# Earlier publication of the early expert table, reordered last-group routing on the vector engine, tighter scatter pacing, and extra tensor-engine warm-up before the expert tiles

A Trainium2 kernel in raw Bass, reviewed for correctness before it was run.

## The reference

~~~python
import numpy as np
import jax
import jax.numpy as jnp
def _softmax(x, axis=-1):
    return jax.nn.softmax(x, axis=axis)
def _gelu(x):
    return jax.nn.gelu(x, approximate=True)
def _silu(x):
    return jax.nn.silu(x)
def _sigmoid(x):
    return jax.nn.sigmoid(x)
def _layernorm(x, axis=-1, eps=1e-05):
    m = jnp.mean(x, axis=axis, keepdims=True)
    v = jnp.var(x, axis=axis, keepdims=True)
    return (x - m) / jnp.sqrt(v + eps)
def _scatter_add(tgt, idx, src, axis=0):
    return tgt.at[idx].add(src)
def _segment_sum(src, seg, n):
    return jax.ops.segment_sum(src, seg, n)
kernel_name = 'mk_flamingo_gated_d1_seqx_r8_4a3878'
def setup_inputs(seed: int=0):
    np.random.seed(seed)
    _w = jnp.asarray
    def _rec_inputs():
        import jax
        import jax.numpy as jnp
        _rk = jax.random.key(seed)
        x = -0.0002928 + 1 * jax.random.normal(jax.random.fold_in(_rk, 1), (16, 128, 128), jnp.float32)
        _lenS = 128 - jax.random.randint(jax.random.fold_in(_rk, 7), (16,), 0, max(1, 128 // 4) + 1, jnp.int32)
        _lenS2 = 128 - jax.random.randint(jax.random.fold_in(_rk, 8), (16,), 0, max(1, 128 // 4) + 1, jnp.int32)
        _ctx_1024P = jax.random.normal(jax.random.fold_in(_rk, 11), (16, 16, 128), jnp.float32)
        _ctx_1024c = jax.random.dirichlet(jax.random.fold_in(_rk, 511), 0.3 * jnp.ones((16,), jnp.float32), (16, 128))
        _ctx_1024t = jnp.einsum('bsk,bkd->bsd', _ctx_1024c, _ctx_1024P)
        _ctx_1024t = _ctx_1024t * jax.lax.rsqrt(jnp.mean(jnp.square(_ctx_1024t)) + 1e-12) * 0.953939
        ctx_1024 = -1.39393e-06 + 0.999914 * (_ctx_1024t + 0.3 * jax.random.normal(jax.random.fold_in(_rk, 611), (16, 128, 128), jnp.float32))
        _g = jax.random.normal(jax.random.fold_in(_rk, 9001), (2, 1), jnp.float32)
        _g = jnp.sign(_g) * jnp.maximum(jnp.abs(_g), 1.0) + (_g == 0) * 1.0
        g_xattn = _g[0]
        g_ffn = _g[1]
        return (x, ctx_1024, g_xattn, g_ffn)
    x, ctx_1024, g_xattn, g_ffn = _rec_inputs()
    def _L0_xattn_setup():
        import jax, jax.numpy as jnp
        import numpy as np
        D = 128
        H = 16
        HD = D // H
        SCALE = float(np.sqrt(HD))
        key = jax.random.key(seed)
        ks = jax.random.split(key, 12)
        B, T = (2, 256)
        std = 1.0 / np.sqrt(D)
        return {'query': jax.random.normal(ks[0], (B, T, D), jnp.float32), 'key_': jax.random.normal(ks[1], (B, T, D), jnp.float32), 'value': jax.random.normal(ks[2], (B, T, D), jnp.float32), 'Wq': jax.random.normal(ks[3], (D, D), jnp.float32) * std, 'bq': jax.random.normal(ks[4], (D,), jnp.float32) * std, 'Wk': jax.random.normal(ks[5], (D, D), jnp.float32) * std, 'bk': jax.random.normal(ks[6], (D,), jnp.float32) * std, 'Wv': jax.random.normal(ks[7], (D, D), jnp.float32) * std, 'bv': jax.random.normal(ks[8], (D,), jnp.float32) * std, 'Wo': jax.random.normal(ks[9], (D, D), jnp.float32) * std, 'bo': jax.random.normal(ks[10], (D,), jnp.float32) * std}
    _L0_xattn_all = _L0_xattn_setup()
    _L0_xattn_in = {k: v for k, v in _L0_xattn_all.items() if k in ('Wq', 'bq', 'Wk', 'bk', 'Wv', 'bv', 'Wo', 'bo')}
    del _L0_xattn_all
    def _L0_ffn_setup():
        import jax, jax.numpy as jnp
        import numpy as np
        B, S, D, E, K = (4, 256, 128, 8, 2)
        H = 4 * D
        key = jax.random.key(seed)
        ks = jax.random.split(key, 4)
        sc = lambda n: 1.0 / np.sqrt(n)
        return {'x': jax.random.normal(ks[0], (B, S, D), jnp.float32), 'gate_w': jax.random.normal(ks[1], (D, E), jnp.float32) * sc(D), 'gate_b': jnp.zeros((E,), jnp.float32), 'w1': jax.random.normal(ks[2], (E, D, H), jnp.float32) * sc(D), 'b1': jnp.zeros((E, H), jnp.float32), 'w2': jax.random.normal(ks[3], (E, H, D), jnp.float32) * sc(H), 'b2': jnp.zeros((E, D), jnp.float32)}
    _L0_ffn_all = _L0_ffn_setup()
    _L0_ffn_in = {k: v for k, v in _L0_ffn_all.items() if k in ('gate_w', 'gate_b', 'w1', 'b1', 'w2', 'b2')}
    del _L0_ffn_all
    return {'x': x, 'ctx_1024': ctx_1024, 'g_xattn': g_xattn, 'g_ffn': g_ffn, 'L0_xattn_Wq': _L0_xattn_in['Wq'], 'L0_xattn_bq': _L0_xattn_in['bq'], 'L0_xattn_Wk': _L0_xattn_in['Wk'], 'L0_xattn_bk': _L0_xattn_in['bk'], 'L0_xattn_Wv': _L0_xattn_in['Wv'], 'L0_xattn_bv': _L0_xattn_in['bv'], 'L0_xattn_Wo': _L0_xattn_in['Wo'], 'L0_xattn_bo': _L0_xattn_in['bo'], 'L0_ffn_gate_w': _L0_ffn_in['gate_w'], 'L0_ffn_gate_b': _L0_ffn_in['gate_b'], 'L0_ffn_w1': _L0_ffn_in['w1'], 'L0_ffn_b1': _L0_ffn_in['b1'], 'L0_ffn_w2': _L0_ffn_in['w2'], 'L0_ffn_b2': _L0_ffn_in['b2']}
def reference(x, ctx_1024, g_xattn, g_ffn, L0_xattn_Wq, L0_xattn_bq, L0_xattn_Wk, L0_xattn_bk, L0_xattn_Wv, L0_xattn_bv, L0_xattn_Wo, L0_xattn_bo, L0_ffn_gate_w, L0_ffn_gate_b, L0_ffn_w1, L0_ffn_b1, L0_ffn_w2, L0_ffn_b2):
    import jax
    import jax.numpy as jnp
    def _L0_xattn_ref(query, key_, value, Wq, bq, Wk, bk, Wv, bv, Wo, bo):
        import jax, jax.numpy as jnp
        import numpy as np
        D = 128
        H = 16
        HD = D // H
        SCALE = float(np.sqrt(HD))
        B, Tq, _ = query.shape
        Q = (query @ Wq.T + bq).reshape(B, Tq, H, HD).transpose(0, 2, 1, 3)
        K = (key_ @ Wk.T + bk).reshape(B, -1, H, HD).transpose(0, 2, 1, 3)
        V = (value @ Wv.T + bv).reshape(B, -1, H, HD).transpose(0, 2, 1, 3)
        scores = jnp.einsum('bhqd,bhkd->bhqk', Q, K) / SCALE
        attn = jax.nn.softmax(scores, axis=-1)
        ctx = jnp.einsum('bhqk,bhkd->bhqd', attn, V)
        ctx = ctx.transpose(0, 2, 1, 3).reshape(B, Tq, D)
        return ctx @ Wo.T + bo
    def _L0_ffn_ref(x, gate_w, gate_b, w1, b1, w2, b2):
        import jax, jax.numpy as jnp
        import numpy as np
        B, S, D, E, K = (4, 256, 128, 8, 2)
        H = 4 * D
        Bx, Sx, Dx = x.shape
        n_exp = w1.shape[0]
        logits = jnp.einsum('bsd,de->bse', x, gate_w) + gate_b
        scores = jax.nn.softmax(logits, axis=-1)
        topk_s, topk_i = jax.lax.top_k(scores, K)
        onehot = jax.nn.one_hot(topk_i, n_exp, dtype=scores.dtype)
        dispatch = jnp.einsum('bske,bsk->bse', onehot, topk_s)
        xf = x.reshape(-1, Dx)
        wf = dispatch.reshape(-1, n_exp)
        out = jnp.zeros_like(xf)
        for i in range(n_exp):
            wi = wf[:, i:i + 1]
            h = jax.nn.relu(xf * wi @ w1[i] + b1[i])
            y = h @ w2[i] + b2[i]
            out = jnp.where(wi > 0, y, out)
        return out.reshape(Bx, Sx, Dx)
    x = x + jnp.tanh(g_xattn[0]) * _L0_xattn_ref(_layernorm(x, axis=-1), ctx_1024, ctx_1024, L0_xattn_Wq, L0_xattn_bq, L0_xattn_Wk, L0_xattn_bk, L0_xattn_Wv, L0_xattn_bv, L0_xattn_Wo, L0_xattn_bo)
    x = x + jnp.tanh(g_ffn[0]) * _L0_ffn_ref(_layernorm(x, axis=-1), L0_ffn_gate_w, L0_ffn_gate_b, L0_ffn_w1, L0_ffn_b1, L0_ffn_w2, L0_ffn_b2)
    return x
_drawn_inputs = setup_inputs
def setup_inputs(seed=0):
    import zlib
    import numpy as np
    out = dict(_drawn_inputs(seed))
    spreads = {'L0_ffn_gate_b': (0.0, 0.1), 'L0_ffn_b1': (0.0, 0.1), 'L0_ffn_b2': (0.0, 0.1)}
    factors = {}
    for name, (base, spread) in spreads.items():
        noise = np.random.default_rng([zlib.crc32(name.encode()), seed]).standard_normal(out[name].shape)
        drawn = base * np.exp(spread * noise) if base else spread * noise
        out[name] = jnp.asarray(drawn.astype(out[name].dtype))
    for name, factor in factors.items():
        out[name] = (out[name] * factor).astype(out[name].dtype)
    return out
~~~

## The kernel before

This version passed the check below.

Parts that the change does not touch are left out, as marked.

~~~python
import numpy as np
import concourse.bass as bass
from concourse import mybir
from contextlib import ExitStack
SEQS, QLEN, D = 16, 128, 128
HEADS, HD = 16, 8
EXPERTS, HID = 8, 512
TOKENS = SEQS * QLEN
P = 128
CHUNK = 4
CT = CHUNK * QLEN
CHUNKS = SEQS // CHUNK
PAIRS = HEADS // 2
TERMS = 6
SLOTS = 8
HALVES = 2
ROWS = 64
RING = 2
NPART = 3
VW = HD + 1
VZ = 2 * VW
HC = HID // P
CAP = TOKENS + P
TILES = TOKENS // P + EXPERTS - 1
XW = D + EXPERTS
RW = 144
SCALE_AT, SHIFT_AT, TOKEN_AT = XW, XW + 1, XW + 2
WROW = HID + HC * D + HC
WARM = 10
EPS = 1e-5
EXP_LEAST = -87.33654475
GROUP = CHUNK
GROUPS = SEQS // GROUP
EARLY = -(-((SEQS - GROUP) * QLEN - EXPERTS * (P - 1)) // P)
LATE = TILES - EARLY
FIRST_PACK = (("wk", D), ("bk", 1), ("wq", D), ("bq", 1), ("ident", P), ("bv", 1))
VALUE_PACK = (("wv", D),)
LATE_PACK = (("wo", D), ("wog", EXPERTS), ("gate_w", EXPERTS), ("centre", P), ("wo_rows", D), ("bo_col", 1),
             ("expert_no", EXPERTS), ("region", EXPERTS), ("upto", EXPERTS * EXPERTS), ("tiles_no", TILES),
             ("token_no", SEQS), ("row_no", 1), ("spare", RW))
HALF_PACK = (("identb", P), ("before", P))
ROW_PACK = (("bo", D), ("bog", EXPERTS), ("gate_b", EXPERTS), ("gates", 2))
TERM_PARTS = {"q": (0, 1, 2, 0, 1, 0), "k": (0, 0, 0, 1, 1, 2)}
def build(nc, io):
    fp32, bf16 = mybir.dt.float32, mybir.dt.bfloat16
    i32, u32 = mybir.dt.int32, mybir.dt.uint32
    ALU, ACT, AX = mybir.AluOpType, mybir.ActivationFunctionType, mybir.AxisListType
    ds = bass.ds
    rows_dram = nc.dram_tensor("rows_dram", [EXPERTS * CAP + P, RW], fp32, kind="Internal").ap()
    with ExitStack() as ctx:
        def sb(name, shape, dt=fp32):
            return ctx.enter_context(nc.sbuf_tensor(name, shape, dt))
        def sem(name):
            return ctx.enter_context(nc.semaphore(name))
# ... lines 55 to 101 left out
        E3 = [P, SEQS, EXPERTS]
        logit, top, shifted, escore, hit = (sb(n, E3) for n in ("logit", "top", "shifted", "escore", "hit"))
        found = sb("found", E3, u32)
        chosenb = [sb(f"chosenb{g}", [P, GROUP + 1, EXPERTS], bf16) for g in range(GROUPS)]
        apart, lead, pickno, esum, erec, w_a, w_b, weight, place = (
            sb(n, [P, SEQS]) for n in ("apart", "lead", "pickno", "esum", "erec", "w_a", "w_b", "weight", "place"))
# ... lines 108 to 112 left out
        past = sb("past", [P, LATE, EXPERTS])
        tile_e, tile_r, tile_at, tile_end = (sb(n, [P, LATE]) for n in ("tile_e", "tile_r", "tile_at", "tile_end"))
        bases, limit, limit_step = sb("bases", [P, GROUPS, EXPERTS]), sb("limit", [P, EXPERTS + 1]), sb("limit_step", [P, EXPERTS])
        again, token = (sb(n, [P, TILES], i32) for n in ("again", "token"))
        past_limit = sb("past_limit", [P, LATE, EXPERTS])
        first_at = sb("first_at", [P, 1])
        tab = sb("tab", [1, 2 * TILES], i32)
        R, LOADS, FETCH = 6, 12, 4
        FLYING, HELD = 2, 3
# ... lines 122 to 135 left out
        pairs = [ctx.enter_context(nc.psum_tensor(f"pair{i}", [P, 2 * CT], fp32)) for i in range(3)]
        act_bank, dve_bank = (ctx.enter_context(nc.psum_tensor(f"bank{i}", [P, CT], fp32)) for i in (6, 7))
# ... lines 138 to 144 left out
        gate_x = dve_bank[:, 392:392 + CHUNK * EXPERTS]
        ranks = dve_bank[:, 424:424 + (GROUP + 1) * EXPERTS].rearrange("p (t e) -> p t e", e=EXPERTS)
        s_first, s_wv, s_row, s_half, s_late, s_b2 = (
            sem(f"{n}_loaded") for n in ("first_pack", "value_pack", "row_pack", "half_pack", "late_pack", "b2_rows"))
# ... lines 149 to 160 left out
        s_v, s_vc = sem("v_projected"), sem("v_ready")
        s_gwp, s_gwc, s_gox, s_wog = (sem(n) for n in ("gate_centred", "gwc_ready", "gate_products_ready", "wog_ready"))
        s_xgp, s_xg, s_xb = sem("x_gate_products_ready"), sem("x_gate_ready"), sem("x_plus_bias_ready")
        s_pool, s_chain = sem("pool_own_order"), sem("dve_own_order")
        s_s1, s_mx, s_nm, s_mt, s_mtc = (sem(n) for n in (
            "score_halves_ready", "maxima_halves_taken", "max_split", "max_transposed", "max_copied"))
        s_mrow = [sem(f"max_rows_stored_{u}") for u in range(4)]
        s_s2, s_exp, s_pv, s_ot, s_ott = (sem(n) for n in (
            "shifted_halves_ready", "probs_halves_ready", "pv_done", "pv_evacuated", "pv_transposed"))
        s_rs, s_norm, s_ht, s_htc, s_wo, s_x1 = (sem(n) for n in (
            "sums_inverted", "heads_normalised", "heads_transposed", "headsT_ready", "output_projected", "x1_ready"))
        s_st2, s_ag2, s_veps2, s_rstd2 = (sem(n) for n in ("x1_stats_ready", "x1_moments_ready", "x1_veps_ready", "x1_rstd_ready"))
        s_shift, s_gexp, s_oh, s_rank, s_routed = (sem(n) for n in (
            "gate_logits_shifted", "gate_exp_ready", "choice_ready", "ranks_ready", "row_places_ready"))
        s_scat, s_scat_last = [sem(f"first_rows_scattered_{u}") for u in range(FLYING)], sem("last_rows_scattered")
        s_base = sem("next_group_bases_ready")
        s_token = sem("tokens_found")
        s_again = sem("rows_read_again_marked")
        s_taba, s_tabb = sem("early_table_ready"), sem("late_table_ready")
        s_tile = [sem(f"tile_loaded_{u}") for u in range(LOADS)]
        s_out = [sem(f"results_stored_{u}") for u in range(FLYING)]
        s_xb2_early = sem("early_rows_with_b2_ready")
        s_wexp, s_b2g, s_w1 = sem("expert_weights_loaded"), sem("b2_gated"), sem("w1_in_place")
        s_z, s_tt, s_ttc, s_up, s_ra, s_rv, s_down, s_xb2, s_res = (sem(n) for n in (
            "rows_scaled", "rows_transposed", "rowsT_ready", "hidden_ready", "relu_by_act", "relu_by_dve",
            "expert_out_ready", "rows_with_b2_ready", "result_ready"))
        class Order:
            def __init__(self, eng, s):
                self.eng, self.sem, self.n, self.at = eng, s, 0, {}
            def after(self, ins):
                self.mark(ins, None)
                self.eng.wait_ge(self.sem, self.n)
            def mark(self, ins, what):
                self.n += 1
                ins.then_inc(self.sem, 1)
                self.at[what] = self.n
            def need(self, what):
                self.eng.wait_ge(self.sem, self.at[what])
        def wait(eng, s, value):
# ... lines 200 to 207 left out
        ALL_STACK = 16 * TERMS
        LAG_MT, LAG_S2, LAG_PV, LAG_HT = 1, 3, 4, 5
        ACT_ROWS = 2
        FRONT_K, FRONT_Q, FRONT_G = {2: 2, 6: 3}, {3: 2, 7: 3}, {4: 2, 8: 3}
        ROUTE, PLACE = {9: 0, 13: 1}, {11: 0, 15: 1}
        def items(n):
            return [n - lag if 0 <= n - lag < SEQS else None for lag in (0, LAG_MT, LAG_S2, LAG_PV, LAG_HT)]
        def pair_uses():
            for n in range(SEQS):
                q, _, s, _, _ = items(n)
                for t in range(HALVES):
                    if s is not None:
                        yield "shifted", s, t
                    if q is not None:
                        yield "score", q, t
# ... lines 223 to 226 left out
        uses = list(pair_uses())
        home = {use: k % 3 for k, use in enumerate(uses)}
        ahead = {use: uses[k - 3] if k >= 3 else ("start", k, 0) for k, use in enumerate(uses)}
        for k, s in enumerate(range(SEQS - LAG_S2, SEQS)):
            for t, last in enumerate((("score", SEQS - 1, 0), ("shifted", SEQS - LAG_S2 - 1, 1))):
                home["shifted", s, t] = home[last]
                ahead["shifted", s, t] = ("shifted", s - 1, t) if k else last
        spare_pair = home["score", SEQS - 1, 1]
        assert sorted({home["shifted", SEQS - 1, 0], home["shifted", SEQS - 1, 1], spare_pair}) == [0, 1, 2]
        late_turned, late_projected = bank[2 * spare_pair], bank[2 * spare_pair + 1][:, 0:XW]
        late_sums = bank[2 * home["shifted", SEQS - 1, 0]][:, 0:HALVES * P].rearrange("p (t q) -> p t q", t=HALVES)
        late_ranks = bank[2 * home["shifted", SEQS - 1, 0] + 1][:, 0:(GROUP + 1) * EXPERTS].rearrange("p (t e) -> p t e", e=EXPERTS)
        last_turned = bank[2 * home["shifted", SEQS - 1, 1]][:, 0:HALVES * P]
        last_projected = bank[2 * home["shifted", SEQS - 1, 1] + 1][:, 0:XW]
        last_heads = bank[2 * home["shifted", SEQS - 1, 0]][:, 0:P]
        late_heads, late_max = late_turned[:, 0:P], late_turned[0:4 * PAIRS, P:P + P // 2].bitcast(bf16)
        def front_bank(n, c):
            if c < 2:
                return bank[{"k": (0, 3), "q": (2, 5)}[n][c]]
            return bank[2 * home[n, c, 0]]
        def turned_bank(c):
            return bank[(1, 4)[c]] if c < 2 else bank[2 * home["k", c, 0] + 1]
        def value_bank(c):
            return bank[6] if c < 2 else bank[2 * home["q", c, 0] + 1]
        def group(g):
            return slice(g * GROUP, (g + 1) * GROUP)
        def out_place(t):
            return bank[5 + (t - EARLY + 1) % 2][:, 0:D]
        block = ctx.enter_context(nc.Block())
        @block.sync
        def _(sp):
# ... lines 258 to 310 left out
            def first_row(t):
                return sp.value_load(tab[0:1, TILES + t:TILES + t + 1], min_val=0, max_val=EXPERTS * CAP)
            def load_tile(t, first):
                wait(sp, s_z, t - FETCH + 1)
                sp.dma_start(rows[t], rows_dram[ds(first, P), :]).then_inc(s_tile[t % LOADS], 16)
            sp.wait_ge(s_taba, 1)
            for u in range(FLYING):
                sp.wait_ge(s_scat[u], 16 * len(range(u, SEQS - GROUP, FLYING)))
            for t in range(EARLY):
                load_tile(t, first_row(t))
            sp.wait_ge(s_tabb, 1)
            held = [first_row(t) for t in range(EARLY, EARLY + HELD)]
            sp.wait_ge(s_spare, 32)
            sp.wait_ge(s_scat_last, 16 * GROUP)
            for t in range(EARLY, TILES):
                load_tile(t, held[t - EARLY] if t < EARLY + HELD else first_row(t))
# ... lines 327 to 329 left out
        def _(pool):
            order = Order(pool, s_pool)
            G = nc.gpsimd
# ... lines 333 to 354 left out
                    pool.wait_ge(s_stack[n][c - RING], ALL_STACK)
                order.after(G.tensor_copy(part[n][c % RING][:, 1, :], rest[n][c % RING][:, :]))
                G.tensor_tensor(part[n][c % RING][:, 2, :], rest[n][c % RING][:, :], part[n][c % RING][:, 1, :], ALU.subtract)\
                 .then_inc(s_low[n], 1)
            def add_bias(c):
                if c == 0:
                    pool.wait_ge(s_gates, 1)
                    pool.wait_ge(s_wog, 1)
                    order.after(G.tensor_tensor(box, box, gates[:, 0:1].to_broadcast([P, XW]), ALU.mult))
                pool.wait_ge(s_xg, c + 1)
                G.tensor_tensor(x[:, chunk(c), :], x[:, chunk(c), :], box.unsqueeze(1).to_broadcast([P, CHUNK, XW]), ALU.add)\
                 .then_inc(s_xb, 1)
            def powers2(g):
                pool.wait_ge(s_veps2, g + 1)
                G.tensor_tensor(rstd2[:, group(g)], veps2[:, group(g)], power[:, group(g)], ALU.pow).then_inc(s_rstd2, 1)
            def scatter(seqs):
                for t in seqs:
                    pool.wait_ge(s_routed, t // GROUP + 1)
                    if t < SEQS - 2 * GROUP:
                        wait(pool, s_scat[t % FLYING], 16 * (t // FLYING))
                    pool.indirect_dma_start(rows_dram, bass.IndirectOffsetOnAxis(ap=rowpos[:, t:t + 1], axis=0),
                                            routed[:, t, :], None).then_inc(s_scat[t % FLYING] if t < SEQS - GROUP else s_scat_last, 16)
            def split_max(n):
                pool.wait_ge(s_mx, HALVES * (n + 1))
                wait(pool, s_mt, n - 1)
                order.after(G.tensor_copy(nmax[n % 2][:, :, 0, :], smax[n % 2][:, :, :]))
                G.tensor_tensor(nmax[n % 2][:, :, 1, :], smax[n % 2][:, :, :], nmax[n % 2][:, :, 0, :], ALU.subtract)\
                 .then_inc(s_nm, 1)
            def gate_b2():
                pool.wait_ge(s_b2, 16)
                G.tensor_scalar(b2g[:, :, :].rearrange("p e d -> p (e d)"), b2g[:, :, :].rearrange("p e d -> p (e d)"),
                                gates[:, 1:2], 0.0, ALU.mult, ALU.add).then_inc(s_b2g, 1)
            powers(0)
            powers(1)
            normalise(1)
            lower_parts("k", 1)
            powers(2)
# ... lines 392 to 438 left out
            def add_b2(t):
                e = pool.value_load(tab[0:1, t:t + 1], min_val=0, max_val=EXPERTS - 1)
                pool.wait_ge(s_tile[t % LOADS], 16 * (t // LOADS + 1))
                G.tensor_tensor(result[t], rows[t][:, 0:D], b2g[:, ds(e, 1), :].rearrange("p a d -> p (a d)"), ALU.add)                 .then_inc(s_xb2_early, 1)
            pool.wait_ge(s_taba, 1)
            pool.wait_ge(s_b2g, 1)
            for t in range(EARLY):
# ... lines 446 to 456 left out
        def _(act):
            A = nc.scalar.activation
# ... lines 459 to 507 left out
            def exponent(s, t):
# ... lines 509 to 511 left out
                A(probs[s % 2][:, t].rearrange("p h g q -> p (h g q)"), pairs[home["shifted", s, t]][:, :], ACT.Exp,
                  scale=HD ** -0.5).then_inc(s_exp, 1)
            def gate_exp(g):
                act.wait_ge(s_shift, g + 1)
                A(escore[:, group(g), :], shifted[:, group(g), :], ACT.Exp).then_inc(s_gexp, 1)
            def copy_max(m, turned=max_turned):
                wait(act, s_mrow[m % 4], 16 * (m // 4))
# ... lines 519 to 527 left out
            for n in range(SEQS):
# ... lines 529 to 547 left out
                if n - 1 in ROUTE:
                    gate_exp(ROUTE[n - 1])
                if s is not None:
                    exponent(s, 1)
# ... lines 552 to 572 left out
            exponent(15, 1)
            gate_exp(2)
            act.wait_ge(s_pv, 15)
            copy_sums(14)
# ... lines 577 to 584 left out
            def copy_w1(t):
                e = act.value_load(tab[0:1, t:t + 1], min_val=0, max_val=EXPERTS - 1)
                A(w1cur[t % R], wexp[:, ds(e, 1), HC * D:WROW].rearrange("p a w -> p (a w)"), ACT.Copy).then_inc(s_w1, 1)
            def scale_rows(t):
                act.wait_ge(s_tile[t % LOADS], 16 * (t // LOADS + 1))
                wait(act, s_tt, t - R + 1)
                A(scaled[t % R], rows[t][:, 0:D], ACT.Identity, bias=rows[t][:, SHIFT_AT:SHIFT_AT + 1],
                  scale=rows[t][:, SCALE_AT:SCALE_AT + 1]).then_inc(s_z, 1)
            def turn_rows(t):
                act.wait_ge(s_tt, t + 1)
                wait(act, s_up, t - R + 1)
                A(rowsT[t % R], bank[0][:, 0:P], ACT.Copy).then_inc(s_ttc, 1)
            def relu(t):
                act.wait_ge(s_up, t + 1)
                wait(act, s_down, t - R + 1)
                for c in range(HC if t < EARLY else HC - 1):
                    ins = A(hidT[t % R][:, c, :], bank[1 + t % 2][:, c * P:(c + 1) * P], ACT.Relu,
                            bias=w1cur[t % R][:, HID + c:HID + c + 1])
                ins.then_inc(s_ra, 1)
            act.wait_ge(s_taba, 1)
            act.wait_ge(s_wexp, 16 * EXPERTS)
            for t in range(EARLY):
                copy_w1(t)
                if t == 2:
                    gate_exp(GROUPS - 1)
            scale_rows(0)
            for t in range(TILES + 1):
                if t + 1 < TILES and t + 1 != EARLY:
                    scale_rows(t + 1)
                if t < TILES:
                    turn_rows(t)
                if t > 0:
                    relu(t - 1)
                if t + 1 == EARLY:
                    scale_rows(t + 1)
        @block.vector
        def _(dve):
            order = Order(dve, s_chain)
            V = nc.vector
            V.memset(onesb[:, :], 1.0).then_inc(s_ones, 1)
            V.memset(qst[:, 0].rearrange("p g t -> p (g t)").bitcast(fp32), 0.0).then_inc(s_clear["q"], 1)
            for g in range(GROUPS):
                V.memset(chosenb[g][:, GROUP, :], 0.0)
            V.memset(done[:, EXPERTS:EXPERTS + 1], 0.0)
            V.memset(again[:, 0:EARLY], 0)
            V.memset(limit[:, EXPERTS:EXPERTS + 1], float(EXPERTS * CAP + P))
            V.memset(routed[:, :, SCALE_AT:RW], 0.0)
            def first_stats(c):
# ... lines 633 to 693 left out
            def second_veps(g):
                dve.wait_ge(s_ag2, GROUP * (g + 1))
                V.tensor_scalar(veps2[:, group(g)], mv2[:, group(g), 1], EPS, None, ALU.add).then_inc(s_veps2, 1)
            GE = [P, GROUP, EXPERTS]
# ... lines 698 to 709 left out
            def sort_logits(g):
# ... lines 711 to 713 left out
                order.mark(ins, "top")
            def shift_logits(g):
                of = group(g)
                order.need("top")
# ... lines 718 to 751 left out
            def invert_sums(g):
# ... lines 753 to 755 left out
                order.mark(V.tensor_tensor(weight[:, of], w_a[:, of], w_b[:, of], ALU.add), "weight")
            def weigh_rows(g):
                of = group(g)
                order.need("weight")
                order.mark(V.tensor_tensor(weight[:, of], weight[:, of], erec[:, of], ALU.mult), "weight")
            def scale_rows(g):
                of = group(g)
                order.need("weight")
                order.mark(V.tensor_tensor(routed[:, of, SCALE_AT], weight[:, of], rstd2[:, of], ALU.mult), "scale")
            def shift_rows(g):
                of = group(g)
                order.need("scale")
                V.scalar_tensor_tensor(out=routed[:, of, SHIFT_AT], in0=mv2[:, of, 0], scalar=-1.0, in1=routed[:, of, SCALE_AT],
                                       op0=ALU.mult, op1=ALU.mult)
            def base(g):
                return region if g == 0 else bases[:, g, :] if g < GROUPS else limit[:, 0:EXPERTS]
            def add_bases(g, ranks=ranks):
                of = group(g)
                order.mark(V.tensor_tensor(hit[:, of, :], ranks[:, 0:GROUP, :], all_rows(base(g)), ALU.add), "hit")
                V.tensor_tensor(base(g + 1), ranks[:, GROUP, :], base(g), ALU.add).then_inc(s_base, 1)
            def keep_chosen(g):
                of = group(g)
                order.need("hit")
                order.mark(V.tensor_tensor(hit[:, of, :], hit[:, of, :], chosenb[g][:, 0:GROUP, :], ALU.mult), "hit")
            def sum_places(g):
                of = group(g)
                order.need("hit")
                order.mark(V.reduce_sum(place[:, of], hit[:, of, :], axis=AX.X), "place")
            def round_places(g):
                of = group(g)
                order.need("place")
                V.tensor_copy(rowpos[:, of], place[:, of]).then_inc(s_routed, 1)
            E88 = [P, EXPERTS, EXPERTS]
            def find_ends(tiles, of_each):
# ... lines 790 to 792 left out
                order.after(V.tensor_tensor(past[:, 0:tiles, :], ends[:, :].unsqueeze(1).to_broadcast(shape),
                                            tiles_no[:, 0:tiles].unsqueeze(2).to_broadcast(shape), ALU.is_le))
                order.after(V.reduce_sum(tile_e[:, 0:tiles], past[:, 0:tiles, :], axis=AX.X))
            def sum_steps(tiles):
                shape = [P, tiles, EXPERTS]
# ... lines 798 to 802 left out
            early_past_ends = past[:, 0:EARLY, :]
            def count_early():
                dve.wait_ge(s_base, GROUPS - 1)
                order.mark(V.tensor_tensor(count_i[:, :], base(GROUPS - 1), region, ALU.subtract), "count")
            def whole_tiles():
                order.need("count")
                order.mark(V.tensor_scalar(count_i[:, :], count_i[:, :], 7, None, ALU.arith_shift_right), "count")
            def keep_whole():
                order.need("count")
                order.mark(V.tensor_copy(full[:, :], count_i[:, :]), "full")
            def strip_by_whole():
                order.need("full")
                order.mark(V.tensor_scalar(adjust[:, :], full[:, :], -float(P), float(CAP), ALU.mult, ALU.add), "adjust")
            def whole_up_to():
                order.mark(V.tensor_tensor(tab8[:, :, :], upto, full[:, :].unsqueeze(1).to_broadcast(E88), ALU.mult), "tab8")
            def early_ends():
                order.need("tab8")
                order.mark(V.reduce_sum(ends[:, :], tab8[:, :, :], axis=AX.X), "ends")
            def early_past():
                order.need("ends")
                order.mark(V.tensor_tensor(early_past_ends, ends[:, :].unsqueeze(1).to_broadcast(E5),
                                           tiles_no[:, 0:EARLY].unsqueeze(2).to_broadcast(E5), ALU.is_le), "past")
            def early_expert():
                order.need("past")
                order.mark(V.reduce_sum(tile_e[:, 0:EARLY], early_past_ends, axis=AX.X), "early_expert")
            def early_steps():
                order.need("early_expert")
                order.mark(V.tensor_tensor(early_past_ends, early_past_ends, adjust[:, :].unsqueeze(1).to_broadcast(E5), ALU.mult),
                           "steps")
            def early_experts_out():
                V.tensor_scalar(tab[:, 0:EARLY], tile_e[0:1, 0:EARLY], float(EXPERTS - 1), None, ALU.min)
            def early_rows():
                order.need("steps")
                order.mark(V.reduce_sum(tile_r[:, 0:EARLY], early_past_ends, axis=AX.X), "early_rows")
            def early_starts():
                order.mark(V.tensor_scalar(tile_at[:, 0:EARLY], tiles_no[:, 0:EARLY], float(P), float(P), ALU.mult, ALU.add),
                           "early_starts")
            def early_rows_out():
                order.need("early_rows")
                order.need("early_starts")
                V.tensor_tensor(tab[:, TILES:TILES + EARLY], tile_at[0:1, 0:EARLY], tile_r[0:1, 0:EARLY], ALU.add).then_inc(s_taba, 1)
            def early_done():
                order.after(V.tensor_tensor(behind[:, :], full[:, :], ends[:, :], ALU.subtract))
                order.after(V.tensor_scalar(behind[:, :], behind[:, :], float(EARLY), 0.0, ALU.add, ALU.max))
                order.after(V.tensor_tensor(done[:, 0:EXPERTS], behind[:, :], full[:, :], ALU.min))
                order.after(V.tensor_tensor(behind[:, :], done[:, 1:EXPERTS + 1], done[:, 0:EXPERTS], ALU.subtract))
                V.tensor_scalar(first_at[:, :], done[:, 0:1], float(P), float(P), ALU.mult, ALU.add)
            def late_table():
                dve.wait_ge(s_base, GROUPS)
                V.tensor_tensor(limit_step[:, :], limit[:, 1:EXPERTS + 1], limit[:, 0:EXPERTS], ALU.subtract)
                order.after(V.scalar_tensor_tensor(out=count_i[:, :], in0=limit[:, 0:EXPERTS], scalar=float(P - 1), in1=region,
                                                   op0=ALU.add, op1=ALU.subtract))
                order.after(V.tensor_scalar(count_i[:, :], count_i[:, :], 7, None, ALU.arith_shift_right))
                order.after(V.tensor_copy(left[:, :], count_i[:, :]))
                order.after(V.tensor_tensor(left[:, :], left[:, :], done[:, 0:EXPERTS], ALU.subtract))
                order.after(V.tensor_tensor(adjust[:, :], behind[:, :], left[:, :], ALU.subtract))
                order.after(V.tensor_scalar(adjust[:, :], adjust[:, :], float(P), float(CAP), ALU.mult, ALU.add))
                find_ends(LATE, left[:, :])
                sum_steps(LATE)
                order.after(V.tensor_scalar(tile_at[:, :], tiles_no[:, 0:LATE], float(P), first_at[:, 0:1], ALU.mult, ALU.add))
                order.after(V.tensor_tensor(tile_r[:, :], tile_at[:, :], tile_r[:, :], ALU.add))
                order.after(V.reduce_sum(tile_end[:, :], past_limit[:, :, :], axis=AX.X))
                order.after(V.tensor_scalar(tile_end[:, :], tile_end[:, :], limit[:, 0:1], -float(P), ALU.add, ALU.add))
                V.tensor_scalar(tab[:, EARLY:TILES], tile_e[0:1, :], float(EXPERTS - 1), None, ALU.min)
                V.tensor_tensor(tab[:, TILES + EARLY:2 * TILES], tile_r[0:1, :], tile_end[0:1, :], ALU.min).then_inc(s_tabb, 1)
                order.after(V.tensor_tensor(tile_at[:, :], tile_r[:, :], tile_end[:, :], ALU.subtract))
                V.tensor_scalar(again[:, EARLY:TILES], tile_at[:, :], row_no, float(TOKENS), ALU.is_gt, ALU.mult).then_inc(s_again, 1)
            def weighted_heads(v, out=pv_turned):
                turned = by_head(out)
# ... lines 872 to 881 left out
            for n in range(SEQS):
# ... lines 883 to 890 left out
                if g1 is not None:
                    shift_logits(g1)
                    find_experts(g1)
                if g2 is not None:
                    pick_later(g2)
                if g3 is not None:
                    keep_chosen(g3)
                    scale_rows(g3)
                if j >= 0 and g0 is None:
                    moments(j)
                if g2 is not None:
                    mark_choice(g2)
                if g3 is not None:
                    sum_places(g3)
                    shift_rows(g3)
                maxima(q, 1)
# ... lines 907 to 946 left out
                if g2 is not None:
                    add_bases(g2)
                    weigh_rows(g2)
            dve.wait_ge(s_ott, 12)
            dve.wait_ge(s_wo, 11)
            dve.wait_ge(s_rank, 2)
            weighted_heads(11)
            add_x(10)
            weigh_rows(1)
            add_bases(1)
            moments(10)
            scale_rows(1)
            keep_chosen(1)
            gather_moments(10)
            shift_rows(1)
            sum_places(1)
            round_places(1)
            dve.wait_ge(s_wo, 12)
# ... lines 965 to 972 left out
            sort_logits(2)
            shift_logits(2)
            find_experts(2)
            how_far_apart(2)
# ... lines 977 to 985 left out
            sum_scores(2)
            keep_chosen(2)
            invert_sums(2)
            sum_places(2)
            weigh_rows(2)
            moments(12)
            scale_rows(2)
            gather_moments(12)
            shift_rows(2)
            round_places(2)
            dve.wait_ge(s_ott, 15)
            weighted_heads(14)
            dve.wait_ge(s_ott, 16)
            weighted_heads(15, last_turned)
            dve.wait_ge(s_wo, 14)
            add_x(13, late_projected)
            moments(13)
            gather_moments(13)
            dve.wait_ge(s_wo, 15)
            add_x(14, last_projected)
            moments(14)
            gather_moments(14)
            dve.wait_ge(s_wo, 16)
            add_x(15, late_projected)
            moments(SEQS - 1)
            gather_moments(SEQS - 1)
            second_veps(GROUPS - 1)
            count_early()
            whole_tiles()
            keep_whole()
            strip_by_whole()
            whole_up_to()
            early_ends()
            scale_logits(GROUPS - 1)
            early_past()
            bias_logits(GROUPS - 1)
            early_expert()
            sort_logits(GROUPS - 1)
            early_steps()
            shift_logits(GROUPS - 1)
            early_experts_out()
            find_experts(GROUPS - 1)
            early_rows()
            early_starts()
            how_far_apart(GROUPS - 1)
            early_rows_out()
            take_lead(GROUPS - 1)
            pick_later(GROUPS - 1)
            mark_choice(GROUPS - 1)
            sum_scores(GROUPS - 1)
            invert_sums(GROUPS - 1)
            weigh_rows(GROUPS - 1)
            scale_rows(GROUPS - 1)
            dve.wait_ge(s_rank, GROUPS)
            add_bases(GROUPS - 1)
            shift_rows(GROUPS - 1)
            keep_chosen(GROUPS - 1)
            sum_places(GROUPS - 1)
            round_places(GROUPS - 1)
            early_done()
            late_table()
            def expert_of(t):
                return dve.value_load(tab[0:1, t:t + 1], min_val=0, max_val=EXPERTS - 1)
            def copy_w1(t, e):
                wait(dve, s_up, t - R + 1)
                wait(dve, s_ra, t - R + 1)
                V.tensor_copy(w1cur[t % R], wexp[:, ds(e, 1), HC * D:WROW].rearrange("p a w -> p (a w)")).then_inc(s_w1, 1)
            def add_b2(t, e):
                dve.wait_ge(s_b2g, 1)
                dve.wait_ge(s_tile[t % LOADS], 16 * (t // LOADS + 1))
                V.tensor_tensor(result[t], rows[t][:, 0:D], b2g[:, ds(e, 1), :].rearrange("p a d -> p (a d)"), ALU.add)\
                 .then_inc(s_xb2, 1)
            def relu(t):
                dve.wait_ge(s_up, t + 1)
                dve.wait_ge(s_w1, t + 1)
                c = HC - 1
                V.tensor_scalar(hidT[t % R][:, c, :], bank[3 + t % 2][:, 0:P], w1cur[t % R][:, HID + c:HID + c + 1], 0.0,
                                ALU.add, ALU.max).then_inc(s_rv, 1)
            def add_out(t):
# ... lines 1065 to 1069 left out
                V.scalar_tensor_tensor(out=result[t], in0=out_place(t), scalar=gates[:, 1:2], in1=result[t],
                                       op0=ALU.mult, op1=ALU.add).then_inc(s_res, 1)
            dve.wait_ge(s_tabb, 1)
            dve.wait_ge(s_w1, EARLY)
            AHEAD = 2
# ... lines 1075 to 1093 left out
        def _(pe):
            M, T = nc.tensor.matmul, nc.tensor.transpose
# ... lines 1096 to 1110 left out
            def gate_of_x(c, where):
                for b in range(CHUNK):
                    ins = M(where[:, b * EXPERTS:(b + 1) * EXPERTS], xnT[c % RING][:, tok(b)], gate_w, start=True, stop=True)
                return ins
            def keep_warm(times, where=bank[5]):
                for k in range(times):
                    M(where, onesb[:, :], onesb[:, 0:1].to_broadcast([P, CT]), start=True, stop=True)
# ... lines 1118 to 1293 left out
            pe.wait_ge(s_exp, HALVES * SEQS - 1)
            rank(2, late_ranks)
            turn_heads(13, late_heads)
            weigh_values(15, late_sums)
            turn_sums(14)
            pe.wait_ge(s_x1, 13)
            project_out(13, late_projected)
            turn_sums(15, last_turned)
            pe.wait_ge(s_htc, 14)
            turn_heads(14, late_heads)
            pe.wait_ge(s_ot, 16)
            turn_heads(15, last_heads)
            project_out(14, last_projected)
            pe.wait_ge(s_x1, 14)
            project_out(15, late_projected)
            pe.wait_ge(s_x1, SEQS)
            keep_warm(8, bank[2 * home["shifted", SEQS - 1, 0]])
            rank(GROUPS - 1)
            pe.wait_ge(s_wexp, 16 * EXPERTS)
            def turn_rows(t):
                pe.wait_ge(s_z, t + 1)
                wait(pe, s_ttc, t)
                T(bank[0][:, 0:P], scaled[t % R], ident).then_inc(s_tt, 1)
            def up(t):
                pe.wait_ge(s_ttc, t + 1)
                pe.wait_ge(s_w1, t + 1)
                wait(pe, s_ra, t - 1)
                wait(pe, s_rv, t - 1 - EARLY)
                for c in range(HC):
                    out = bank[1 + t % 2][:, c * P:(c + 1) * P] if t < EARLY or c < HC - 1 else bank[3 + t % 2][:, 0:P]
                    ins = M(out, w1cur[t % R][:, c * P:(c + 1) * P], rowsT[t % R], start=True, stop=True)
                ins.then_inc(s_up, 1)
            def down(t):
                if t == EARLY:
                    pe.wait_ge(s_tabb, 1)
                e = pe.value_load(tab[0:1, t:t + 1], min_val=0, max_val=EXPERTS - 1)
                wait(pe, s_res, t - 1)
                if t >= EARLY:
# ... lines 1332 to 1344 left out
def kernel(x, ctx_1024, g_xattn, g_ffn, L0_xattn_Wq, L0_xattn_bq, L0_xattn_Wk, L0_xattn_bk, L0_xattn_Wv, L0_xattn_bv,
# ... lines 1346 to 1360 left out
    values = {
# ... lines 1362 to 1368 left out
        "expert_no": np.tile(e.astype(f), (P, 1)), "region": np.tile((e * CAP + P).astype(f), (P, 1)),
        "upto": np.tile((e[None, :] <= e[:, None]).astype(f).reshape(1, -1), (P, 1)),
        "tiles_no": np.tile(np.arange(TILES, dtype=f), (P, 1)),
# ... lines 1372 to 1384 left out
    for name, v in arrays.items():
        v = np.ascontiguousarray(v)
        feed[f"in_{name}"] = v
        io[name] = nc.dram_tensor(f"in_{name}", v.shape, mybir.dt.from_np(v.dtype), kind="ExternalInput").ap()
    io["out"] = nc.dram_tensor("out", [TOKENS, D], mybir.dt.float32, kind="ExternalOutput").ap()
# ... lines 1390 to 1393 left out
~~~

## The change

The edit shortens the stretch between the last attention sequence and the first expert tile. The expert numbers of the early tiles get their own semaphore, `s_early_e`, so the scalar engine can fetch the w1 rows without waiting for the row starts, and the last gate exponent is issued as soon as its logits are shifted. Vector-engine steps of the tile table are moved into gaps of the last routing group, and that group's place and scale chains are interleaved. The scatters of the third group now also keep at most two DMAs per pair of semaphores in flight, and ten more dummy matmuls keep the tensor engine's clock up.

~~~diff
--- before.py
+++ after.py
@@ -175,9 +175,9 @@
         s_scat, s_scat_last = [sem(f"first_rows_scattered_{u}") for u in range(FLYING)], sem("last_rows_scattered")
         s_base = sem("next_group_bases_ready")
         s_token = sem("tokens_found")
         s_again = sem("rows_read_again_marked")
-        s_taba, s_tabb = sem("early_table_ready"), sem("late_table_ready")
+        s_early_e, s_taba, s_tabb = (sem(n) for n in ("early_experts_ready", "early_table_ready", "late_table_ready"))
         s_tile = [sem(f"tile_loaded_{u}") for u in range(LOADS)]
         s_out = [sem(f"results_stored_{u}") for u in range(FLYING)]
         s_xb2_early = sem("early_rows_with_b2_ready")
         s_wexp, s_b2g, s_w1 = sem("expert_weights_loaded"), sem("b2_gated"), sem("w1_in_place")
@@ -369,9 +369,9 @@
                 G.tensor_tensor(rstd2[:, group(g)], veps2[:, group(g)], power[:, group(g)], ALU.pow).then_inc(s_rstd2, 1)
             def scatter(seqs):
                 for t in seqs:
                     pool.wait_ge(s_routed, t // GROUP + 1)
-                    if t < SEQS - 2 * GROUP:
+                    if t < SEQS - GROUP:
                         wait(pool, s_scat[t % FLYING], 16 * (t // FLYING))
                     pool.indirect_dma_start(rows_dram, bass.IndirectOffsetOnAxis(ap=rowpos[:, t:t + 1], axis=0),
                                             routed[:, t, :], None).then_inc(s_scat[t % FLYING] if t < SEQS - GROUP else s_scat_last, 16)
             def split_max(n):
@@ -600,14 +600,13 @@
                 for c in range(HC if t < EARLY else HC - 1):
                     ins = A(hidT[t % R][:, c, :], bank[1 + t % 2][:, c * P:(c + 1) * P], ACT.Relu,
                             bias=w1cur[t % R][:, HID + c:HID + c + 1])
                 ins.then_inc(s_ra, 1)
-            act.wait_ge(s_taba, 1)
+            gate_exp(GROUPS - 1)
+            act.wait_ge(s_early_e, 1)
             act.wait_ge(s_wexp, 16 * EXPERTS)
             for t in range(EARLY):
                 copy_w1(t)
-                if t == 2:
-                    gate_exp(GROUPS - 1)
             scale_rows(0)
             for t in range(TILES + 1):
                 if t + 1 < TILES and t + 1 != EARLY:
                     scale_rows(t + 1)
@@ -829,9 +828,10 @@
                 order.need("early_expert")
                 order.mark(V.tensor_tensor(early_past_ends, early_past_ends, adjust[:, :].unsqueeze(1).to_broadcast(E5), ALU.mult),
                            "steps")
             def early_experts_out():
-                V.tensor_scalar(tab[:, 0:EARLY], tile_e[0:1, 0:EARLY], float(EXPERTS - 1), None, ALU.min)
+                order.need("early_expert")
+                V.tensor_scalar(tab[:, 0:EARLY], tile_e[0:1, 0:EARLY], float(EXPERTS - 1), None, ALU.min).then_inc(s_early_e, 1)
             def early_rows():
                 order.need("steps")
                 order.mark(V.reduce_sum(tile_r[:, 0:EARLY], early_past_ends, axis=AX.X), "early_rows")
             def early_starts():
@@ -1000,19 +1000,19 @@
             dve.wait_ge(s_wo, 14)
             add_x(13, late_projected)
             moments(13)
             gather_moments(13)
+            count_early()
             dve.wait_ge(s_wo, 15)
             add_x(14, last_projected)
             moments(14)
             gather_moments(14)
+            whole_tiles()
             dve.wait_ge(s_wo, 16)
             add_x(15, late_projected)
             moments(SEQS - 1)
             gather_moments(SEQS - 1)
             second_veps(GROUPS - 1)
-            count_early()
-            whole_tiles()
             keep_whole()
             strip_by_whole()
             whole_up_to()
             early_ends()
@@ -1020,11 +1020,11 @@
             early_past()
             bias_logits(GROUPS - 1)
             early_expert()
             sort_logits(GROUPS - 1)
+            early_experts_out()
+            shift_logits(GROUPS - 1)
             early_steps()
-            shift_logits(GROUPS - 1)
-            early_experts_out()
             find_experts(GROUPS - 1)
             early_rows()
             early_starts()
             how_far_apart(GROUPS - 1)
@@ -1033,15 +1033,15 @@
             pick_later(GROUPS - 1)
             mark_choice(GROUPS - 1)
             sum_scores(GROUPS - 1)
             invert_sums(GROUPS - 1)
-            weigh_rows(GROUPS - 1)
-            scale_rows(GROUPS - 1)
             dve.wait_ge(s_rank, GROUPS)
             add_bases(GROUPS - 1)
+            weigh_rows(GROUPS - 1)
+            keep_chosen(GROUPS - 1)
+            scale_rows(GROUPS - 1)
+            sum_places(GROUPS - 1)
             shift_rows(GROUPS - 1)
-            keep_chosen(GROUPS - 1)
-            sum_places(GROUPS - 1)
             round_places(GROUPS - 1)
             early_done()
             late_table()
             def expert_of(t):
@@ -1308,8 +1308,9 @@
             project_out(15, late_projected)
             pe.wait_ge(s_x1, SEQS)
             keep_warm(8, bank[2 * home["shifted", SEQS - 1, 0]])
             rank(GROUPS - 1)
+            keep_warm(10, bank[2 * home["shifted", SEQS - 1, 0]])
             pe.wait_ge(s_wexp, 16 * EXPERTS)
             def turn_rows(t):
                 pe.wait_ge(s_z, t + 1)
                 wait(pe, s_ttc, t)
~~~

## The check

The check is the build for the chip, then a run in the instruction-level simulator with its race detector on. The run must end, and the outputs must be finite and agree with the reference within bounds. The ways it can end:

A. it passes
B. a data race: two accesses to the same memory (SBUF, PSUM or DRAM) that nothing orders, a PSUM bank conflict among them
C. a semaphore race: a wait that different increments can meet, or an increment or clear that is not ordered with a wait and can change what the wait sees
D. deadlock or hang: instructions wait on each other for ever, whether the build finds the cycle, the simulator stops, or the run times out
E. NaN or inf turns up in an output or on the way
F. wrong values: finite, but they differ from the reference by more than the check allows
G. a read of memory that was never written or still holds another tile's data, or an access out of bounds
H. the build refuses the kernel: no space, an operand or instruction that the hardware rules do not allow, or a check of the builder such as low-precision accumulation
I. the chip stops the program with an error

## The review, before the run

The constants are EARLY = ceil((1536 − 1016)/128) = 5, TILES = 23, LATE = 18, R = 6 and GROUPS = 4.

**ACT reads `tab` after `s_early_e` instead of `s_taba`.** This is the riskiest edit. ACT's `copy_w1` loads only `tab[0:1, t:t+1]` for t < 5. Those words are written by `early_experts_out`, which now carries `.then_inc(s_early_e, 1)`: one increment, one wait for 1.
- The later DVE writes to `tab` cover columns 5–22, 23–27 and 28–45, so their bytes are disjoint. ACT's reads of columns 3 and 4 were already unordered with the late writes before the change.
- PE's `value_load` in `down(t)` is ordered through `s_w1` and, by way of `s_tile`, through `s_taba`. Pool and SP still wait `s_taba`, whose instruction follows `early_experts_out` on the same in-order engine.
- `scale_rows` on ACT waits `s_tile`, and SP issues those loads only after `s_taba`.
- `w1cur[0..4]` is filled a little earlier. The DVE has already waited `s_wo` 16 by then, so PE's attention work is finished.

**RAW on `tile_e`.** `early_experts_out` used to sit behind `early_steps`, which did the waiting. It now does its own `order.need("early_expert")`. `early_steps` overwrites `past` in place and has the same need. `adjust` was marked before `early_expert`, so the cumulative count covers it too.

**`gate_exp(GROUPS - 1)` ahead of the table wait.** It waits `s_shift` ≥ 4, which `shift_logits(3)` gives. Nothing on the DVE up to that point needs a later ACT instruction; the x1 chain needs only ACT copies that precede it. `s_early_e` comes from an instruction before `shift_logits(3)`, so there is no cycle. `sum_scores(3)` receives its exponent earlier than before.

**`count_early` and `whole_tiles` moved up.** `count_early` waits `s_base` ≥ 3, and `add_bases(2)` has already run, since `keep_chosen(2)` is above. `whole_tiles` and `keep_whole` each do `need("count")`, and Python-time marks follow the new order. No visible code touches `count_i` in between.

**Last routing group.** The order is now `add_bases`, `weigh_rows`, `keep_chosen`, `scale_rows`, `sum_places`, `shift_rows`, `round_places`.
- Each consumer has its need: "weight", "hit", "weight", "hit", "scale", "place".
- `s_rank` ≥ 4 depends on the choice marks, which are earlier, so moving `weigh_rows` behind it cannot block.
- `shift_rows` directly before `round_places` means `s_routed` publishes SHIFT_AT by in-order completion. Group 2 already does exactly that.
- `add_bases` before `weigh_rows` matches the main loop for `g2`.

**Scatter waits.** For t = 8, 9 the wait is 64, with four earlier DMAs on that semaphore (0, 2, 4, 6 or 1, 3, 5, 7). For t = 10, 11 it is 80, with five earlier. Each wait equals the full total issued so far, so no partial completion can meet it. The totals remain 6 × 16 = 96, as SP expects. `s_scat_last` still totals 64. Only Pool's own DMAs are awaited, so no engine cycle arises.

**`keep_warm(10, ...)`.** It writes `bank[2 * home["shifted", SEQS - 1, 0]]`, the bank of the `keep_warm(8, ...)` before `rank(3)`. Its earlier readers (`late_sums`, `last_heads`) finished before `s_x1` reached 16. During the new matmuls the DVE reads `ranks` in bank 7, a different bank, and ACT's visible work (`gate_exp`, `copy_w1`) touches no PSUM. Tile-phase writers are later PE instructions and their readers wait on those. No group is open in that bank, and every dummy matmul is start and stop, so no open group is harmed.

**Build.** The edit adds one semaphore and no SBUF or PSUM. The Trainium overview gives 256 semaphores per core, of which some are reserved; the listed names suggest a count below that.

**Numerics.** The arithmetic is the same on the same operands; only the order of independent steps moved.

**Least trust.** The early `w1cur` write deserves the least, because its allocation lines are not shown. An alias with a DVE buffer used between `early_experts_out` and `early_rows_out` would race, but nothing points to one.

Chances: A 92%, B 3%, C 1%, D 1.5%, E 0.3%, F 1%, G 0.4%, H 0.6%, I 0.2%.

Forecast: A.

## The result

The version passed the check. It also gave the right result on a Trainium2 chip.

## An earlier try

An earlier version of this change failed with a data race:

~~~text
RaceCondition: Single-core race (core 0)
READ(tile_e) without proper synchronization with prior op WRITE(tile_e) which is DVE instruction #277, but this READ is only synchronized with DVE instructions through #276.
Prior Instruction I-2250 : DVE TensorReduce wait:S[dve_own_order]>=58 out=[dt.float32@tile_e_set:[[18, 128], [1, 5]]] in=[dt.float32@past_set:[[144, 128], [8, 5], [1, 8]]] op=AluOpType.add axis=AxisListType.X  update:S[dve_own_order]++1
Current Instruction I-2256 : DVE TensorScalarPtr out=[dt.int32@tab_set:[[46, 1], [1, 5]]] in=[dt.float32@tile_e_set:[[18, 1], [1, 5]], 7] op0=AluOpType.min reverse0=False op1=AluOpType.bypass reverse1=False apply_transpose=False is_tensor_scalar_addr=False is_scalar_tensor_tensor=False is_tensor_tensor_scan=False negate_second_output=False  update:S[early_experts_ready]++1
~~~

From that version to this one:

~~~diff
--- before.py
+++ after.py
@@ -364,19 +364,19 @@
                 pool.wait_ge(s_xg, c + 1)
                 G.tensor_tensor(x[:, chunk(c), :], x[:, chunk(c), :], box.unsqueeze(1).to_broadcast([P, CHUNK, XW]), ALU.add)\
                  .then_inc(s_xb, 1)
             def powers2(g):
                 pool.wait_ge(s_veps2, g + 1)
                 G.tensor_tensor(rstd2[:, group(g)], veps2[:, group(g)], power[:, group(g)], ALU.pow).then_inc(s_rstd2, 1)
             def scatter(seqs):
                 for t in seqs:
                     pool.wait_ge(s_routed, t // GROUP + 1)
-                    if t < SEQS - 2 * GROUP:
+                    if t < SEQS - GROUP:
                         wait(pool, s_scat[t % FLYING], 16 * (t // FLYING))
                     pool.indirect_dma_start(rows_dram, bass.IndirectOffsetOnAxis(ap=rowpos[:, t:t + 1], axis=0),
                                             routed[:, t, :], None).then_inc(s_scat[t % FLYING] if t < SEQS - GROUP else s_scat_last, 16)
             def split_max(n):
                 pool.wait_ge(s_mx, HALVES * (n + 1))
                 wait(pool, s_mt, n - 1)
                 order.after(G.tensor_copy(nmax[n % 2][:, :, 0, :], smax[n % 2][:, :, :]))
                 G.tensor_tensor(nmax[n % 2][:, :, 1, :], smax[n % 2][:, :, :], nmax[n % 2][:, :, 0, :], ALU.subtract)\
                  .then_inc(s_nm, 1)
@@ -823,18 +823,19 @@
                                            tiles_no[:, 0:EARLY].unsqueeze(2).to_broadcast(E5), ALU.is_le), "past")
             def early_expert():
                 order.need("past")
                 order.mark(V.reduce_sum(tile_e[:, 0:EARLY], early_past_ends, axis=AX.X), "early_expert")
             def early_steps():
                 order.need("early_expert")
                 order.mark(V.tensor_tensor(early_past_ends, early_past_ends, adjust[:, :].unsqueeze(1).to_broadcast(E5), ALU.mult),
                            "steps")
             def early_experts_out():
+                order.need("early_expert")
                 V.tensor_scalar(tab[:, 0:EARLY], tile_e[0:1, 0:EARLY], float(EXPERTS - 1), None, ALU.min).then_inc(s_early_e, 1)
             def early_rows():
                 order.need("steps")
                 order.mark(V.reduce_sum(tile_r[:, 0:EARLY], early_past_ends, axis=AX.X), "early_rows")
             def early_starts():
                 order.mark(V.tensor_scalar(tile_at[:, 0:EARLY], tiles_no[:, 0:EARLY], float(P), float(P), ALU.mult, ALU.add),
                            "early_starts")
             def early_rows_out():
                 order.need("early_rows")
@@ -1302,18 +1303,19 @@
             turn_heads(14, late_heads)
             pe.wait_ge(s_ot, 16)
             turn_heads(15, last_heads)
             project_out(14, last_projected)
             pe.wait_ge(s_x1, 14)
             project_out(15, late_projected)
             pe.wait_ge(s_x1, SEQS)
             keep_warm(8, bank[2 * home["shifted", SEQS - 1, 0]])
             rank(GROUPS - 1)
+            keep_warm(10, bank[2 * home["shifted", SEQS - 1, 0]])
             pe.wait_ge(s_wexp, 16 * EXPERTS)
             def turn_rows(t):
                 pe.wait_ge(s_z, t + 1)
                 wait(pe, s_ttc, t)
                 T(bank[0][:, 0:P], scaled[t % R], ident).then_inc(s_tt, 1)
             def up(t):
                 pe.wait_ge(s_ttc, t + 1)
                 pe.wait_ge(s_w1, t + 1)
                 wait(pe, s_ra, t - 1)
~~~

## Which parts matter

Each of these was run through the same check:

- the change without its part at lines 373 to 604 (from `if t < SEQS - 2 * GROUP:`) of the kernel before: deadlocked ("DeadlockException: Deadlock detected! / simulate(): machine quiescent with 18 timeline(s) still parked — deadlock: /   core 0 I-1496: parked on SemWait { wait: SyncWait { sync_type: semaphore, id: 205, ant_name: Some("tile_loaded_5"), wait_mode: sem_ge_imm, wait_value: Some(16), wait_reg: None }, receive_overhead_ns: 8 }")
- the change without its part at lines 608 to 833 (from `if t == 2:`) of the kernel before: failed with a data race ("RaceCondition: Single-core race (core 0) / READ(tile_e) without proper synchronization with prior op WRITE(tile_e) which is DVE instruction #277, but this READ is only synchronized with DVE instructions through #276. / Prior Instruction I-2256 : DVE TensorReduce wait:S[dve_own_order]>=58 out=[dt.float32@tile_e_set:[[18, 128], [1, 5]]] in=[dt.float32@past_set:[[144, 128], [8, 5], [1, 8]]] op=AluOpType.add axis=AxisListType.X  update:S[dve_own_order]++1")

## Why

**The read of `tile_e` in `early_experts_out`.** Two of the three failing runs stopped at this place.
- The writer is the reduction in `early_expert`: `V.reduce_sum(tile_e[:, 0:EARLY], early_past_ends, axis=AX.X), "early_expert"`. The reader is the `tensor_scalar` that fills `tab[:, 0:EARLY]`. Both run on the vector engine, and the check wants a semaphore wait between them even there.
- Before the change the read came after `early_steps` and `shift_logits(GROUPS - 1)`. `early_steps` waits with `order.need("early_expert")`. `shift_logits` waits with `order.need("top")`, a later mark on the same counting semaphore. Either wait covered the read, so the function needed none of its own.
- The change puts the read directly behind `sort_logits(GROUPS - 1)`, ahead of both waits. The new line `order.need("early_expert")` takes their place.
- The earlier try had the move without that line, and the detector reported the read as "only synchronized with DVE instructions through #276" while the write is #277.
- The run without lines 608 to 833 also loses that line and gives the same report, apart from the writer's instruction id. It also drops the `s_early_e` increment and issues the last `gate_exp` twice, but the race is what it reported.

**The last gate exponent.** The change moves `gate_exp(GROUPS - 1)` from the `copy_w1` loop to just before the table wait.
- It waits `s_shift` ≥ 4. `shift_logits(GROUPS - 1)` gives the fourth increment and needs nothing later from the scalar engine.
- The run without lines 373 to 604 keeps the deletion of the old call but not the new one, so the call is gone altogether. It also restores the `s_taba` wait and the looser pacing, both of which the version before passed with.
- In code order on the vector engine, `sum_scores(GROUPS - 1)` comes before `round_places(GROUPS - 1)` and `late_table`. On SP, the loads from tile 5 on come after the waits for `s_tabb` and `s_scat_last`. The parked wait is `tile_loaded_5` ≥ 16, which is tile 5, since tile 17 would need 32.
- The wait in `sum_scores` is presumably on `s_gexp`; its lines are left out. If so, the vector engine stops there, the last scatters and the late table never come, and tile 5 is never loaded. This is a missing increment rather than a cycle.

**`s_early_e` in place of `s_taba` on the scalar engine.** `copy_w1` reads only columns 0 to 4 of `tab`. The instruction that writes them carries `.then_inc(s_early_e, 1)`. Later `tab` writes use columns 5 and up. Had that increment stayed off, `act.wait_ge(s_early_e, 1)` could not have been met (not run alone).

**Scatter pacing.** For t = 8 and 9 the wait is 64, after four DMAs on that semaphore. For t = 10 and 11 it is 80, after five. Each is the full total issued, so no partial completion can meet it. SP still waits for 6 × 16 = 96.

**Interleaved place and scale chains.** Each consumer keeps its own `need`: "weight", "hit", "scale" or "place". `round_places` stays last and publishes through `s_routed`, directly behind `shift_rows`, as group 2 already did in the version that passed.

**Not settled.** No run isolates the pacing change, the `s_early_e` wait, the ten extra warm-up matmuls or the reordered last group. The version before passed with the looser pacing, so nothing shows the tighter one was needed for this check. Whether the earlier try would have given wrong numbers on a chip was not run. The Trainium skill's page "VectorE: DVE Perf Modes" reports stale reads between consecutive instructions and says that, in the cases it measured, one intervening instruction removes them; here `sort_logits` lies between.

## On a chip

This version also gave the right result on a Trainium2 chip, so for that run values and termination are not open. A simulator pass alone does not show what the extra `keep_warm` matmuls gain in time, because the tensor clock depends on a free-running activity window; this rests on the Trainium skill's page "TensorE: Matmul & The Clock Gate", and no timing is shown.

## The review in hindsight

The forecast was right. The deciding step was "`early_experts_out` used to sit behind `early_steps`, which did the waiting. It now does its own `order.need("early_expert")`." That is exactly the line whose absence made the earlier try race. The review left out that `shift_logits`, through `order.need("top")`, also covered the old position, which changes nothing in the verdict.

The step on `gate_exp(GROUPS - 1)` was right too. It followed `s_shift` and `s_early_e` back to vector instructions that need nothing later from the scalar engine.

The one real flaw is the ranking. The review gave the least trust to an early `w1cur` write, on an alias that it said itself nothing points to, and called the `tab` read the riskiest edit. The diff showed a better candidate: an unmarked read moved ahead of the two waits that had covered it, held safe by one added line. The earlier try and one of the two part runs broke there.

## What to carry to other kernels

When an instruction is moved earlier on one engine, list the waits it used to stand behind and find which of them covered its operands; a read with no wait of its own may have been safe only through a neighbour's. On the vector engine, program order alone does not satisfy the race detector for a read after a write. When a call that signals a semaphore is moved, check that exactly one call remains: with the last gate exponent removed, the run ended in a deadlock whose report shows a wait for a tile load, on another semaphore.
